# A change to a kernel

A Trainium2 kernel in raw Bass. Each change is traced through the code before it is run; then its result is given, and at the end why.

## The inputs

From the reference program:

~~~python
kernel_name = 'mk_cond_resid_d2_seqx_r8_9a8d7d'
~~~

The reference program's inputs, by name, type and shape:

~~~text
x: float32 [128, 32, 256]
itok_Bx257_0_4111: int32 [128, 257]
itok_B_37_3939: int32 [128]
itok_B_0_7: int32 [128]
fside_8xS_0: float32 [8, 32]
L0_cond_Wq: float32 [256, 256]
L0_cond_Wk: float32 [128, 256]
L0_cond_Wv: float32 [128, 256]
L0_cond_Wo: float32 [256, 256]
L0_cond_q_norm_scale: float32 [32]
L0_cond_k_norm_scale: float32 [32]
L0_cond_k_blocks: float32 [4112, 4, 16, 32]
L0_cond_v_blocks: float32 [4112, 4, 16, 32]
L1_cond_weights: float32 [8, 32, 32]
~~~

## The kernel

This version passes the check below. Parts that the changes do not touch are left out, as marked.

~~~python
from contextlib import ExitStack
import concourse.bass as bass
from concourse import mybir
ALU = mybir.AluOpType
ACT = mybir.ActivationFunctionType
AX = mybir.AxisListType.X
F32 = mybir.dt.float32
BF16 = mybir.dt.bfloat16
I32 = mybir.dt.int32
I16 = mybir.dt.int16
P = 128
B, T, D = 128, 32, 256
G, M, HD = 4, 2, 32
HALF = HD // 2
GH = G * HD
BLOCK = 16
NBLK = 257
CBLK = 16 * NBLK
WINDOW = 128
TILES = B * T // P
SEEN_AT = 7
K_SCATTERS, Q_SCATTERS = 14, 5
BT = P // T
ROW = 2 * GH
PAIR = 2
NR = 80
WIN = PAIR * NR
NSUB = 8
NW = 3
JW = WINDOW // BLOCK + 3
RB = BLOCK // PAIR
RING = 8
LAG = 1
GT = 4
NGRP = TILES // GT
SCALE = float(D) ** -0.5
EPS = 1e-6
BIG = 2.0 ** 100
MISS = 131072.0
MAGIC = 12582912.0
INV2PI = 0.15915494309189535
TWO_PI = (6.28125, 0.00193500518798828125, 3.019915981956753e-07)
HALF_PI = 1.5707963267948966
PI_IN = 3.1415925
CONST_COLS = [("iota", NBLK), ("upos", WIN), ("inv", HALF), ("jwin", JW), ("tcol", 1), ("batch", 1), ("oprow", RB), ("eps", 1),
              ("ident", P), ("dmask", T), ("blk1", P), ("bdm", BT), ("earlier", 5 * P)]
CO = {}
NCONST = 0
# ... lines 49 to 51 left out
def attention_kernel(nc, xT, x, table, p0, p0T, subj, wkvT, wqT, woT, qs, ks, cache, wsub, consts, sel4, out):
    blk_dram = nc.dram_tensor("block_scratch", [B, JW], F32, kind="Internal").ap()
    ws_dram = nc.dram_tensor("subject_scratch", [B, HD * (HD + 1)], F32, kind="Internal").ap()
    merged = nc.dram_tensor("merged_blocks", [B * NW * BLOCK, ROW], F32, kind="Internal").ap()
    mask_dram = nc.dram_tensor("mask_scratch", [TILES, T, BT, WIN], BF16, kind="Internal").ap()
    with ExitStack() as ctx:
        def sb(name, shape, dt=F32):
            return ctx.enter_context(nc.sbuf_tensor(name, shape, dt))
        def sem(name):
            return ctx.enter_context(nc.semaphore(name))
        bank = [ctx.enter_context(nc.psum_tensor(f"bank{i}", [P, 512], F32)) for i in range(8)]
# ... lines 63 to 95 left out
        gidx = sb("gidx", [NR, 2, B], I32)
        gcur = [sb(f"gcur{i}", [NR, 2, BT], I32) for i in range(2)]
# ... lines 98 to 115 left out
        mask = [sb(f"mask{i}", [P, BT, WIN], BF16) for i in range(2)]
# ... lines 117 to 132 left out
        kT, sm, pr = ([tflat[:, (2 * a + i) * 2 * WIN:(2 * a + i + 1) * 2 * WIN].rearrange("p (m w) -> p m w", m=2)
                       for i in range(2)] for a in range(3))
        nmax = [sb(f"nmax{i}", [P, M]) for i in range(2)]
        pT = [sb(f"pT{i}", [P, PAIR, M, P]) for i in range(2)]
        rsum = [sb(f"rsum{i}", [P, BT * M]) for i in range(2)]
# ... lines 138 to 145 left out
        def c(name):
            return cst[:, CO[name][0]:CO[name][1]]
# ... lines 148 to 161 left out
        mask_in = [sem(f"mask_in{i}") for i in range(2)]
# ... lines 163 to 199 left out
        win_in = [sem(f"win_in{i}") for i in range(RING)]
        gcur_done = sem("gcur_done")
        pool_passed = sem("pool_passed")
        dve_passed = sem("dve_passed")
        kt_ps = sem("kt_ps")
        kt_done = sem("kt_done")
        s_done = sem("s_done")
        sm_done = sem("sm_done")
        exp_done = sem("exp_done")
        pt_ps = sem("pt_ps")
        pt_done = sem("pt_done")
        pv_done = sem("pv_done")
        rinv_done = sem("rinv_done")
# ... lines 213 to 226 left out
        proj_bank = [(bank[a], bank[a + 1]) for a in (0, 2, 6)]
        def alone(eng, sem_):
            eng.sem_inc(sem_, 1)
        def sizes(cnt):
            heads = G if cnt < NGRP else 2 * G
            return cnt % 2, "k" if cnt < NGRP else "q", heads, GT * heads * HD, cnt % NGRP
        def rope_a(eng, cnt):
            k, w, heads, n, grp = sizes(cnt)
            eng.wait_ge(nrm_done, cnt + 1)
            if cnt >= 2:
                eng.wait_ge(rope_done, cnt - 1)
            a = nrm[:, k, 0:n].rearrange("p (t h d) -> p t h d", t=GT, h=heads)
            cc = ccss[w][0][:, grp * GT:(grp + 1) * GT, :].rearrange("p t (o d) -> p t o d", o=1)\
                .broadcast_to([P, GT, heads, HD])
            eng.tensor_tensor(ra[:, k, 0:n].rearrange("p (t h d) -> p t h d", t=GT, h=heads), a, cc, ALU.mult)\
                .then_inc(ra_done, 1)
        def runs(emit):
            def driver(eng):
                emit(0, True, False)
                with eng.Fori(1, B // 8 - 1) as it:
                    emit(it, False, False)
                emit(B // 8 - 1, False, True)
            return driver
        @block.sync
        def _(sp):
            sp.dma_start(tab_i[:, :], table).then_inc(idx_in, 16)
            sp.dma_start(p0_i[:, 0:1], p0.rearrange("(b o) -> b o", o=1)).then_inc(idx_in, 16)
            sp.dma_start(subj_i[:, :], subj.rearrange("(b o) -> b o", o=1)).then_inc(subj_in, 16)
            sp.dma_start(cst[:, :], consts).then_inc(cst_in, 16)
            def load_xt(grp):
                sp.dma_start(qT[:, grp * GT:(grp + 1) * GT, :, :], xT[:, grp * GT:(grp + 1) * GT, :, :]).then_inc(xt_in[grp], 16)
            load_xt(0)
            load_xt(1)
            sp.wait_ge(blk_rdy, 1)
            sp.dma_start(blk_dram, blkw[:, :]).then_inc(blk_stored, 16)
            sp.wait_ge(blk_stored, 16)
            sp.dma_start(wrow[:, :, :].rearrange("p b j -> p (b j)"),
                         blk_dram.rearrange("b j -> (b j)").partition_broadcast(P)).then_inc(wrow_in, 16)
            for grp in range(2, 6):
                load_xt(grp)
            sp.wait_ge(ws_got, 16)
            sp.dma_start(ws_dram, wall).then_inc(ws_stored, 16)
            sp.wait_ge(ws_stored, 16)
            for q in range(BT):
                sp.dma_start(wsg[q * HD:(q + 1) * HD, :, :],
                             ws_dram.rearrange("(i q) (c e) -> q c i e", q=BT, c=HD)[q]).then_inc(ws_in, 16)
            sp.wait_ge(blk_out[0], 16)
            for grp in range(6, NGRP):
                load_xt(grp)
            sp.wait_ge(mask_out, 16 * BT)
            def load_mask(tile, k):
                for g in range(G):
                    sp.dma_start(mask[k][g * T:(g + 1) * T, :, :].rearrange("t q w -> t (q w)"),
                                 mask_dram[bass.ds(tile, 1), :, :, :].rearrange("i t q w -> (i t) (q w)"))\
                        .then_inc(mask_in[k], 16)
            def load_x(tile, k):
                sp.dma_start(xin[k][:, :], x[bass.ts(tile, P), :]).then_inc(x_in[k], 16)
            def step(it, first, last_):
                for k in range(2):
                    tile = it * 2 + k
                    if not last_:
                        sp.wait_ge(sm_done, tile * 4 + 4)
                        load_mask(tile + 2, k)
                        sp.wait_ge(x1_done, tile + 1)
                        load_x(tile + 2, k)
                    sp.wait_ge(ob_done, tile + 1)
                    sp.dma_start(out[bass.ts(tile, P), :], ob[k][:, :]).then_inc(o_out[k], 16)
            for k in range(2):
                load_mask(k, k)
                load_x(k, k)
            runs(step)(sp)
            for k in range(2):
                sp.wait_ge(o_out[k], 16 * (TILES // 2))
        @block.gpsimd
        def _(pool):
            pool.wait_ge(subj_in, 16)
            pool.indirect_dma_start(wall, None, wsub, bass.IndirectOffsetOnAxis(ap=subj_i[:, :], axis=0),
                                    bounds_check=NSUB - 1, oob_is_err=False).then_inc(ws_got, 16)
            for i in range(2):
                pool.memset(qbd[i][:, :, :, :], 0.0).then_inc(zeroed, 1)
# ... lines 307 to 309 left out
            def fetch_blocks(i, w):
                pool.indirect_dma_start(blk_st[i], None, cache.rearrange("(r a) c -> r (a c)", a=BLOCK),
                                        bass.IndirectOffsetOnAxis(ap=blk_i[:, w:w + 1], axis=0),
                                        bounds_check=CBLK - 1, oob_is_err=False).then_inc(blk_in[i], 16)
            def store_blocks(i, w):
                pool.wait_ge(blk_in[i], 16)
                pool.dma_start(merged.rearrange("(b w o) c -> b w (o c)", w=NW, o=BLOCK)[:, w, :], blk_st[i])\
                    .then_inc(blk_out[w], 16)
# ... lines 318 to 322 left out
            def tables(w, sc_):
                cc, ss = ccss[w]
                lo_b, hi_b = (sc_[:, h * HALF:(h + 1) * HALF].rearrange("p (o d) -> p o d", o=1)
                              .broadcast_to([P, TILES, HALF]) for h in range(2))
                pool.tensor_tensor(cc[:, :, 0:HALF], cs[:, :, :], lo_b, ALU.mult)
                pool.tensor_tensor(cc[:, :, HALF:HD], cs[:, :, :], hi_b, ALU.mult)
                pool.tensor_tensor(ss[:, :, 0:HALF], minus_sn[:, :, :], hi_b, ALU.mult)
                pool.tensor_tensor(ss[:, :, HALF:HD], sn[:, :, :], lo_b, ALU.mult).then_inc(rope_rdy, 1)
# ... lines 331 to 336 left out
            def scatter(i):
                if i % GT == 0:
                    pool.wait_ge(rope_done, i // GT + 1)
                    pool.wait_ge(vcopy, 2 * (i // GT) + 2)
                pool.indirect_dma_start(merged, bass.IndirectOffsetOnAxis(ap=sidx[:, i:i + 1], axis=0), kvn[:, i, :], None,
                                        bounds_check=B * NW * BLOCK - 1, oob_is_err=False).then_inc(scat, 16)
            for w in range(NW):
                pool.wait_ge(blk_out[w], 16)
# ... lines 345 to 353 left out
            def gather_old(index, k):
                pool.indirect_dma_start(kv[k][0:NR, :, :, :].rearrange("p a b c -> p (a b c)"), None,
                                        cache.rearrange("(r a) c -> r (a c)", a=PAIR),
                                        bass.IndirectOffsetOnAxis(ap=index, axis=0),
                                        bounds_check=CBLK * RB - 1, oob_is_err=False).then_inc(old_in[k], 16)
            def gather_new(index, k):
                pool.indirect_dma_start(kv[k][0:NR, :, :, :].rearrange("p a b c -> p (a b c)"), None,
                                        merged.rearrange("(r a) c -> r (a c)", a=PAIR),
                                        bass.IndirectOffsetOnAxis(ap=index, axis=0),
                                        bounds_check=B * NW * RB - 1, oob_is_err=False).then_inc(win_in[k], 16)
            pool.wait_ge(gidx_rdy, 1)
            pool.wait_ge(zeroed, 8)
# ... lines 366 to 368 left out
            for n in range(RING - LAG):
                pool.wait_ge(old_in[n], 16)
                gather_new(gidx[:, 1, n:n + 1], n)
                if n + 4 < RING:
                    gather_old(gidx[:, 0, n + 4:n + 5], n + 4)
            def step(it, first, last_):
                for k in range(2):
                    tile = it * 2 + k
                    if not last_:
                        pool.wait_ge(gcur_done, tile + 1)
                    for j in range(4):
                        if not last_:
                            pool.wait_ge(pv_done, tile * 4 + (j + 1))
                            alone(pool, pool_passed)
                            gather_old(gcur[k][:, 0, j:j + 1], 4 * k + j)
                        if last_ and (k == 1 or j >= LAG):
                            continue
                        kn, jn = (k, j - LAG) if j >= LAG else (1 - k, j + 4 - LAG)
                        pool.wait_ge(old_in[4 * kn + jn], 16 * (it + (1 if kn > k else 2)))
                        alone(pool, pool_passed)
                        gather_new(gidx[:, 1, 4 + jn:5 + jn] if first and kn > k else gcur[kn][:, 1, jn:jn + 1], 4 * kn + jn)
            runs(step)(pool)
        @block.scalar
        def _(act):
            act.dma_start(small_i[:, 0, :], p0T).then_inc(small_in, 16)
            act.dma_start(sel4_sb[:, :], sel4).then_inc(small_in, 16)
            act.dma_start(wkv[:, :, :], wkvT.rearrange("(c p) n -> p c n", p=P)).then_inc(w_in, 16)
            act.dma_start(wq[:, :, :], wqT.rearrange("(c p) n -> p c n", p=P)).then_inc(w_in, 16)
            act.dma_start(wo[:, :, :], woT.rearrange("(m p) n -> p m n", p=P)).then_inc(w_in, 16)
            act.dma_start(qs_sb[:, :], qs.partition_broadcast(P)).then_inc(w_in, 16)
            act.dma_start(ks_sb[:, :], ks.partition_broadcast(P)).then_inc(w_in, 16)
            u2 = c("upos").rearrange("p (e n) -> p e n", e=PAIR)
            NLOW = WINDOW // PAIR
            def masks(tiles):
                for i in tiles:
                    nc.scalar.activation(mrow[:, i, :, 0:NLOW], u2[:, :, 0:NLOW], ACT.Relu, bias=lo[:, i:i + 1], scale=-BIG)
                    nc.scalar.activation(mrow[:, i, :, NLOW:NR], u2[:, :, NLOW:NR], ACT.Relu, bias=hi[:, i:i + 1], scale=BIG)\
                        .then_inc(mrow_rdy, 1)
            def store_masks():
                act.wait_ge(mrow_rdy, TILES)
                for q in range(BT):
                    act.dma_start(mask_dram[:, :, q, :].rearrange("i t w -> t i w"),
                                  mrow[q * T:(q + 1) * T, :, :, :].rearrange("p i e n -> p i (e n)")).then_inc(mask_out, 16)
            act.wait_ge(cst_in, 16)
            act.wait_ge(bounds_rdy, 1)
            masks(range(0, 8))
            act.wait_ge(ang_rdy, 1)
            nc.scalar.activation(sn[:, :, :], red[:, :, :], ACT.Sin).then_inc(sin_done, 1)
            act.wait_ge(ang_rdy, 2)
            nc.scalar.activation(cs[:, :, :], kk[:, :, :], ACT.Sin).then_inc(sin_done, 1)
            nc.scalar.activation(minus_sn[:, :, :], red[:, :, :], ACT.Sin, scale=-1.0).then_inc(sin_done, 1)
            def root(grp_cnt, k, n):
                act.wait_ge(ss_done, grp_cnt + 1)
                nc.scalar.activation(rms[:, k, 0:n], ssum[:, k, 0:n], ACT.Sqrt, bias=c("eps"), scale=1.0 / HD)\
                    .then_inc(rms_done, 1)
            def squares(cnt):
                k = cnt % 2
                for h in range(2):
                    act.wait_ge(proj_done, cnt * 2 + (h + 1))
                    if h == 0 and cnt >= 2:
                        act.wait_ge(ss_done, cnt - 1)
                    ps = proj_bank[cnt % 3][h]
                    src = ps[:, :].rearrange("p (t n) -> p t n", t=2)
                    if cnt == SEEN_AT // GT and h == 0:
                        act.wait_ge(found_ps, 1)
                    if cnt < NGRP:
                        nc.scalar.activation(sq[:, k, h * 2 * GH:(h + 1) * 2 * GH].rearrange("p (t n) -> p t n", t=2),
                                             src[:, :, 0:GH], ACT.Square).then_inc(sq_done, 1)
                        nc.scalar.activation(kvn[:, slice(cnt * GT + 2 * h, cnt * GT + 2 * h + 2), GH:ROW], src[:, :, GH:2 * GH], ACT.Copy)\
                            .then_inc(vcopy, 1)
                    else:
                        nc.scalar.activation(sq[:, k, h * 4 * GH:(h + 1) * 4 * GH], ps[:, :], ACT.Square)\
                            .then_inc(sq_done, 1)
            def evac(grp):
                for h in range(2):
                    act.wait_ge(qt_ps, 2 * grp + h + 1)
                    nc.scalar.activation(qT[:, slice(grp * GT + 2 * h, grp * GT + 2 * h + 2), :, :].rearrange("p t m q -> p (t m q)"),
                                         bank[4 + h][:, :], ACT.Copy).then_inc(qt_done, 1)
            def clear_kv(i):
                act.wait_ge(blk_out[1], 16)
                act.wait_ge(blk_out[2], 16)
                zero = c("iota")[64:P, 0:1].broadcast_to([P - 64, RING // 4 * PAIR * ROW])
                nc.scalar.activation(kv_all[64:P, i * RING // 4:(i + 1) * RING // 4, :, :, :].rearrange("p r a b c -> p (r a b c)"),
                                     zero, ACT.Copy).then_inc(zeroed, 1)
            squares(0)
            squares(1)
            masks(range(8, 14))
            for cnt in range(2 * NGRP):
                if cnt >= 2:
                    squares(cnt)
                if cnt < 6:
                    masks(range(14 + 3 * cnt, 17 + 3 * cnt))
                elif cnt == 6:
                    store_masks()
                if 8 <= cnt < 12:
                    clear_kv(cnt - 8)
                root(cnt, cnt % 2, GT * G if cnt < NGRP else GT * 2 * G)
                if cnt >= NGRP + 3:
                    evac(cnt - NGRP - 3)
            for grp in range(NGRP - 3, NGRP):
                evac(grp)
            def kt_evac(m, k):
                act.wait_ge(kt_ps, m + 1)
                nc.scalar.activation(kT[k][:, :, :].rearrange("p b (e n) -> p (b e) n", e=PAIR),
                                     bank[4][:, :].rearrange("p (b n) -> p b n", b=4)[:, :, 0:NR],
                                     ACT.Copy).then_inc(kt_done, 1)
            def make_qbd(tile, k, g):
                nc.scalar.activation(qbd[k][g * HD:(g + 1) * HD, :, :, g * T:(g + 1) * T],
                                     qT[g * HD:(g + 1) * HD, bass.ds(tile, 1), :, :].rearrange(
                                         "p o m (q t) -> p (o q) m t", q=BT), ACT.Copy, scale=-1.0).then_inc(qbd_done, 1)
            act.wait_ge(zeroed, 8)
            act.wait_ge(qt_done, NB1)
            for g in range(G):
                make_qbd(0, 0, g)
            kt_evac(0, 0)
            def step(it, first, last_):
                for j in range(8):
                    n = it * 8 + j
                    b2 = j % 2
                    act.wait_ge(sm_done, n + 1)
                    if not (first and j < 2):
                        act.wait_ge(pt_ps, n - 1)
                    if j % 4 == 0 and not first:
                        act.wait_ge(rinv_done, it * 2 + (j // 4 - 1))
                    for m in range(M):
                        col = (j % 4) * M + m
                        ins = nc.scalar.activation(pr[b2][:, m, :], sm[b2][:, m, :], ACT.Exp,
                                                   bias=nmax[b2][:, m:m + 1], scale=-1.0,
                                                   accum_out=rsum[j // 4][:, col:col + 1])
                    ins.then_inc(exp_done, 1)
                    if j % 2 == 0 and not (last_ and j == 6):
                        if not (first and j == 0):
                            act.wait_ge(s_done, n)
                        kt_evac(it * 4 + (j // 2 + 1), (j // 2 + 1) % 2)
                    if not (last_ and j >= 4):
                        if j % 4 == 0 and not (first and j == 0):
                            act.wait_ge(s_done, n)
                        for g in ((0,), (1, 2), (3,), ())[j % 4]:
                            make_qbd(it * 2 + (j // 4 + 1), (j // 4 + 1) % 2, g)
            runs(step)(act)
        @block.vector
        def _(dve):
            n_chain = [0]
            def link(ins):
                n_chain[0] += 1
                ins.then_inc(chain, 1)
                dve.wait_ge(chain, n_chain[0])
            V = nc.vector
            dve.wait_ge(small_in, 32)
            link(V.tensor_scalar(small_i[:, 1, :], small_i[:, 0, :], 1, None, ALU.bitwise_and))
            V.tensor_copy(small[:, :, :], small_i[:, :, :]).then_inc(small_rdy, 1)
            dve.wait_ge(idx_in, 32)
            V.tensor_copy(tab[:, :], tab_i[:, :])
            V.tensor_scalar(p0_i[:, 1:2], p0_i[:, 0:1], 4, None, ALU.arith_shift_right)
            link(V.tensor_scalar(p0_i[:, 2:3], p0_i[:, 0:1], BLOCK - 1, None, ALU.bitwise_and))
            V.tensor_copy(pra[:, 0:1], p0_i[:, 2:3])
            V.tensor_copy(pra[:, 1:2], p0_i[:, 1:2])
            link(V.tensor_scalar(p0_i[:, 0:1], p0_i[:, 2:3], 1, None, ALU.add))
            link(V.tensor_scalar(p0_i[:, 0:1], p0_i[:, 0:1], 1, None, ALU.arith_shift_right))
            V.tensor_copy(pra[:, 2:3], p0_i[:, 0:1])
            dve.wait_ge(cst_in, 16)
            link(V.tensor_scalar(slot[:, :], c("jwin"), pra[:, 1:2], 0.0, ALU.add, ALU.max))
            link(V.tensor_scalar(slot[:, :], slot[:, :], float(NBLK - 1), None, ALU.min))
            for j in range(JW):
                link(V.scalar_tensor_tensor(junk[:, :], c("iota"), slot[:, j:j + 1], tab[:, :], ALU.is_equal, ALU.mult,
                                            accum_out=blkw[:, j:j + 1]))
            V.tensor_copy(blk_i[:, :], blkw[:, JW - NW:JW]).then_inc(blk_rdy, 1)
            dve.wait_ge(small_ps, 1)
            ps = bank[4]
            V.tensor_scalar(pos[:, :], ps[:, 0:TILES], c("tcol"), None, ALU.add)
            link(V.tensor_scalar(par[:, :], ps[:, TILES:2 * TILES], 1.0, None, ALU.mult))
            link(V.scalar_tensor_tensor(nlo[:, :], ps[:, 0:TILES], -128.0, par[:, :], ALU.add, ALU.add))
            V.tensor_scalar(nlo2[:, :], par[:, :], c("tcol"), -1.0, ALU.subtract, ALU.add)
            link(V.tensor_scalar(hi[:, :], par[:, :], -1.0, c("tcol"), ALU.mult, ALU.add))
            V.tensor_scalar(hi[:, :], hi[:, :], 128.0, -BIG, ALU.add, ALU.mult)
            link(V.tensor_tensor(nlo[:, :], nlo[:, :], nlo2[:, :], ALU.min))
            link(V.tensor_scalar(lo[:, :], nlo[:, :], -BIG, None, ALU.mult))
            dve.sem_inc(bounds_rdy, 1)
# ... lines 547 to 549 left out
            def reduced(dest, shift):
                link(V.tensor_scalar(kk[:, :, :], ang[:, :, :], INV2PI, shift / (2 * 3.141592653589793), ALU.mult, ALU.add))
                link(V.tensor_scalar(kk[:, :, :], kk[:, :, :], MAGIC, None, ALU.add))
                link(V.tensor_scalar(kk[:, :, :], kk[:, :, :], MAGIC, None, ALU.subtract))
                link(V.scalar_tensor_tensor(dest[:, :, :], kk[:, :, :], -TWO_PI[0], ang[:, :, :], ALU.mult, ALU.add))
                link(V.scalar_tensor_tensor(dest[:, :, :], kk[:, :, :], -TWO_PI[1], dest[:, :, :], ALU.mult, ALU.add))
                link(V.scalar_tensor_tensor(dest[:, :, :], kk[:, :, :], -TWO_PI[2], dest[:, :, :], ALU.mult, ALU.add))
# ... lines 557 to 560 left out
            link(V.tensor_scalar(cs[:, :, :], cs[:, :, :], HALF_PI, PI_IN, ALU.add, ALU.min))
            V.tensor_scalar(kk[:, :, :], cs[:, :, :], -PI_IN, None, ALU.max).then_inc(ang_rdy, 1)
            dve.wait_ge(w_in, 80)
            for sc_ in (qs_sb, ks_sb):
# ... lines 565 to 626 left out
            def sums(cnt):
                k, _, heads, n, grp = sizes(cnt)
                dve.wait_ge(sq_done, 2 * cnt + 2)
                V.tensor_reduce(ssum[:, k, 0:GT * heads], sq[:, k, 0:n].rearrange("p (a d) -> p a d", d=HD), AX, ALU.add)\
                    .then_inc(ss_done, 1)
            def invert(cnt):
                k, _, heads, _, _ = sizes(cnt)
                dve.wait_ge(rms_done, cnt + 1)
                V.reciprocal(rin[:, k, 0:GT * heads], rms[:, k, 0:GT * heads]).then_inc(rin_done, 1)
            def norm(cnt):
                k, _, heads, n, grp = sizes(cnt)
                dve.wait_ge(rin_done, cnt + 1)
                for h in range(2):
                    src = proj_bank[cnt % 3][h][:, :].rearrange("p (t a d) -> p t a d", t=2, d=HD)[:, :, 0:heads, :]
                    rv = rin[:, k, h * 2 * heads:(h + 1) * 2 * heads].rearrange("p (t a o) -> p t a o", t=2, o=1)\
                        .broadcast_to([P, 2, heads, HD])
                    ins = V.tensor_tensor(nrm[:, k, h * n // 2:(h + 1) * n // 2].rearrange("p (t a d) -> p t a d", t=2, d=HD),
                                          src, rv, ALU.mult)
                ins.then_inc(nrm_done, 1)
            def rope_b(cnt):
                k, w, heads, n, grp = sizes(cnt)
                if grp == 0:
                    dve.wait_ge(rope_rdy, 1 + cnt // NGRP)
                dve.wait_ge(nrm_done, cnt + 1)
                v4 = nrm[:, k, 0:n].rearrange("p (t a d) -> p t a d", t=GT, d=HD)
                o4 = rb[:, k, 0:n].rearrange("p (t a d) -> p t a d", t=GT, d=HD)
                ss = ccss[w][1][:, grp * GT:(grp + 1) * GT, :].rearrange("p t (o d) -> p t o d", o=1)
                for h in range(2):
                    ins = V.tensor_tensor(o4[:, :, :, h * HALF:(h + 1) * HALF], v4[:, :, :, (1 - h) * HALF:(2 - h) * HALF],
                                          ss[:, :, :, h * HALF:(h + 1) * HALF].broadcast_to([P, GT, heads, HALF]), ALU.mult)
                ins.then_inc(rb_done, 1)
            def roped(cnt):
                k, _, heads, n, grp = sizes(cnt)
                dve.wait_ge(rb_done, cnt + 1)
                dve.wait_ge(ra_done, cnt + 1)
                if cnt < NGRP:
                    dest = kvn[:, grp * GT:(grp + 1) * GT, 0:GH]
                else:
                    if grp >= 2:
                        dve.wait_ge(qt_ps, 2 * grp - 2)
                    dest = qr[:, k, :, :, :].rearrange("p t m q -> p t (m q)")
                V.tensor_tensor(dest, ra[:, k, 0:n].rearrange("p (t n) -> p t n", t=GT),
                                rb[:, k, 0:n].rearrange("p (t n) -> p t n", t=GT), ALU.add).then_inc(rope_done, 1)
            dve.wait_ge(blk_out[0], 16)
            sums(0)
            for cnt in range(2 * NGRP):
# ... lines 673 to 683 left out
                if cnt == 0:
                    dve.wait_ge(dst_ps, 1)
                    V.tensor_copy(sidx[:, :], bank[5][:, 128:128 + TILES]).then_inc(sidx_rdy, 1)
                elif cnt == 4:
                    gather_rows()
                elif cnt == 8:
                    dve.wait_ge(rows_ps, 1)
                    V.tensor_copy(gidx[:, :, :].rearrange("p s b -> p (s b)"), bank[4][0:NR, 0:2 * B]).then_inc(gidx_rdy, 1)
            roped(2 * NGRP - 1)
            def pt_evac(n, k, free):
                dve.wait_ge(pt_ps, n + 1)
                if free is not None:
                    dve.wait_ge(pv_done, free)
                V.tensor_copy(pT[k][0:NR, :, :, :].rearrange("p e m q -> p (e m q)"), bank[2 + k][0:NR, :])\
                    .then_inc(pt_done, 1)
            def diag(tile, k):
                dve.wait_ge(exp_done, tile * 4 + 4)
                V.reciprocal(rinv[:, :], rsum[k][:, :]).then_inc(rinv_done, 1)
                dve.wait_ge(rinv_done, tile + 1)
                V.tensor_tensor(rdiag[:, :, :], c("dmask").rearrange("p (o t) -> p o t", o=1).broadcast_to([P, BT * M, T]),
                                rinv[:, :].rearrange("p (n o) -> p n o", o=1).broadcast_to([P, BT * M, T]), ALU.mult)\
                    .then_inc(rdiag_done, 1)
            def rbc_copy(tile):
                dve.wait_ge(pv_done, tile * 4 + 4)
                dve.wait_ge(r_done, tile + 1)
                V.tensor_copy(rbc[:, :, :].rearrange("p a t -> p (a t)"), bank[5][:, 256:512]).then_inc(rbc_done, 1)
            def normed(tile, k, wait_wo):
                rbc_copy(tile)
                dve.wait_ge(rbc_done, tile + 1)
                if wait_wo:
                    dve.wait_ge(wo_done, tile)
                V.tensor_tensor(oT[:, :, :, :].rearrange("p m b t -> p b m t"),
                                bank[5][:, 0:256].rearrange("p (b m t) -> p b m t", b=BT, m=M),
                                rbc[:, :, :].rearrange("p (b m) t -> p b m t", b=BT), ALU.mult).then_inc(on_done, 1)
            def residual(tile, k, it2):
                dve.wait_ge(wo_done, tile + 1)
                dve.wait_ge(x_in[k], it2)
                V.tensor_tensor(x1[k][:, :], bank[6][:, 0:D], xin[k][:, :], ALU.add).then_inc(x1_done, 1)
            def result(tile, k, stored):
                dve.wait_ge(l1_done, tile + 1)
                if stored is not None:
                    dve.wait_ge(o_out[k], stored)
                V.scalar_tensor_tensor(ob[k][:, :], bank[7][:, 0:D], wsg[:, bass.ds(tile, 1), HD:HD + 1].rearrange("p o d -> p (o d)"),
                                       x1[k][:, :], ALU.add, ALU.add).then_inc(ob_done, 1)
            def step(it, first, last_):
                for j in range(8):
                    n = it * 8 + j
                    b2 = j % 2
                    if j % 4 == 0:
                        dve.wait_ge(mask_in[j // 4], it * 64 + 64)
                    dve.wait_ge(s_done, n + 1)
                    if not (first and j < 2):
                        dve.wait_ge(exp_done, n - 1)
                    alone(dve, dve_passed)
                    for m in range(M):
                        ins = V.tensor_tensor_reduce(out=sm[b2][:, m, :], in0=bank[b2][:, m * WIN:(m + 1) * WIN],
                                                     in1=mask[j // 4][:, j % 4, :],
                                                     scale=SCALE, scalar=3.0e38, op0=ALU.add, op1=ALU.min,
                                                     accum_out=nmax[b2][:, m:m + 1])
                    ins.then_inc(sm_done, 1)
                    if j % 4 == 1 and not last_:
                        for q in range(BT):
                            dve.wait_ge(win_in[j - 1 + q], 16 * (it + 1))
                        alone(dve, dve_passed)
                        V.tensor_copy(gcur[j // 4][:, :, :], gidx[:, :, bass.ds(it * 8 + (4 * (j // 4) + RING), 4)])\
                            .then_inc(gcur_done, 1)
                    tl = it * 2 + (j // 4 - 1)
                    tk = (j // 4 + 1) % 2
                    tail = not (first and j < 4)
                    if j % 4 == 0 and tail:
                        diag(tl, tk)
                        make_wbd(tl, tk, not (isinstance(it, int) and tl <= 1))
                    if not (first and j == 0):
                        pt_evac(n - 1, (j - 1) % 2, None if first and j <= 2 else n - 2)
                    if not tail or j % 4 == 0:
                        continue
                    if j % 4 == 1:
                        normed(tl, tk, not (first and j < 8 and j // 4 == 1))
                    elif j % 4 == 2:
                        residual(tl, tk, 16 * (it + 1) if j > 4 else 16 * it)
                    else:
                        result(tl, tk, None if first else (16 * it if j > 4 else 16 * (it - 1)) if not isinstance(it, int)
                               else max(0, 16 * it if j > 4 else 16 * (it - 1)) or None)
            def make_wbd(tile, k, used):
                if used:
                    dve.wait_ge(l1_done, tile - 1)
                w = wsg[:, bass.ds(tile, 1), 0:HD].broadcast_to([P, BT, HD])
                m = c("bdm").rearrange("p (q o) -> p q o", o=1).broadcast_to([P, BT, HD])
                V.tensor_tensor(wbd[k][:, :, :], w, m, ALU.mult).then_inc(wbd_done, 1)
            dve.wait_ge(zeroed, 8)
            dve.wait_ge(ws_in, 16 * BT)
            step(0, True, False)
            step(1, False, False)
            with dve.Fori(2, B // 8 - 1) as it:
                step(it, False, False)
            step(B // 8 - 1, False, True)
            tl = TILES - 1
            diag(tl, 1)
            pt_evac(B - 1, 1, B - 2)
            make_wbd(tl, 1, True)
            normed(tl, 1, True)
            residual(tl, 1, 16 * (TILES // 2))
            result(tl, 1, 16 * (TILES // 2 - 1))
        @block.tensor
        def _(pe):
            mm = nc.tensor.matmul
            pe.wait_ge(small_rdy, 1)
            mm(bank[4][:, 0:2 * TILES], sel4_sb[:, :], small[:, :, :].rearrange("q a i -> q (a i)"),
               start=True, stop=True).then_inc(small_ps, 1)
            pe.wait_ge(w_in, 80)
            def project(cnt):
                w = wkv if cnt < NGRP else wq
                pe.wait_ge(xt_in[cnt % NGRP], 16)
                if cnt >= 3:
                    pe.wait_ge(nrm_done, cnt - 2)
                    pe.wait_ge(vcopy, 2 * min(cnt - 2, NGRP))
                    pe.wait_ge(sq_done, 2 * (cnt - 2))
                for h in range(2):
                    for t2 in range(2):
                        for c_ in range(2):
                            ins = mm(proj_bank[cnt % 3][h][:, t2 * 2 * GH:(t2 + 1) * 2 * GH],
                                     qT[:, cnt % NGRP * GT + 2 * h + t2, c_, :], w[:, c_, :],
                                     start=(c_ == 0), stop=(c_ == 1))
                    ins.then_inc(proj_done, 1)
            def q_transposes(grp, k):
                pe.wait_ge(rope_done, NGRP + grp + 1)
                for h in range(2):
                    if grp >= 1:
                        pe.wait_ge(qt_done, 2 * grp - 1 + h)
                    for t2 in range(2):
                        for m in range(M):
                            ins = nc.tensor.transpose(bank[4 + h][:, (t2 * M + m) * P:(t2 * M + m + 1) * P],
                                                      qr[:, k, 2 * h + t2, m, :], ident)
                    ins.then_inc(qt_ps, 1)
# ... lines 818 to 820 left out
            for w in range(NW):
                for w2 in range(NW):
                    ins = mm(bank[5][:, w * (BLOCK + 1):(w + 1) * (BLOCK + 1)], same[:, w2, w, :], cover[:, w2, :],
                             start=(w2 == 0), stop=(w2 == NW - 1))
            ins.then_inc(lost_ps, 1)
            pe.wait_ge(names_rdy, 1)
            pe.wait_ge(seen_rdy, 1)
            for j in range(JW):
                for w2 in range(NW):
                    ins = mm(bank[4][:, 128 + 3 * j:131 + 3 * j], seen[:, w2, j, :], names[:, w2, :],
                             start=(w2 == 0), stop=(w2 == NW - 1))
            ins.then_inc(found_ps, 1)
# ... lines 833 to 846 left out
            for grp in range(NGRP - 3, NGRP):
                q_transposes(grp, grp % 2)
            def keys_t(slots, landed, free):
                if free is not None:
                    pe.wait_ge(kt_done, free)
                for i, s in enumerate(slots):
                    pe.wait_ge(win_in[s], landed)
                    for e in range(PAIR):
                        ins = nc.tensor.transpose(bank[4][:, (i * PAIR + e) * P:(i * PAIR + e + 1) * P],
                                                  kv[s][:, e, 0, :], ident)
                ins.then_inc(kt_ps, 1)
            def scores(j, n, pair, tile, free):
                pe.wait_ge(kt_done, pair + 1)
                pe.wait_ge(qbd_done, tile * G + G)
                if free is not None:
                    pe.wait_ge(sm_done, free)
                for m in range(M):
                    ins = mm(bank[j % 2][:, m * WIN:(m + 1) * WIN], qbd[(j // 4) % 2][:, j % 4, m, :],
                             kT[(j // 2) % 2][:, j % 2, :], start=True, stop=True)
                ins.then_inc(s_done, 1)
            def pv(n, j, free):
                k = j % 2
                pe.wait_ge(pt_done, n)
                if free is not None:
                    pe.wait_ge(on_done, free)
                for e in range(PAIR):
                    for g in range(G):
                        ins = mm(bank[5][g * HD:(g + 1) * HD, (j % 4) * 64:(j % 4) * 64 + 64],
                                 kv[j][:, e, 1, g * HD:(g + 1) * HD], pT[k][:, e, :, g * T:(g + 1) * T],
                                 start=(e == 0), stop=(e == PAIR - 1))
                ins.then_inc(pv_done, 1)
            def recips(tile, free):
                pe.wait_ge(rdiag_done, tile + 1)
                if free:
                    pe.wait_ge(on_done, tile)
                mm(bank[5][:, 256:512], c("blk1"), rdiag[:, :, :].rearrange("p a t -> p (a t)"),
                   start=True, stop=True).then_inc(r_done, 1)
            def out_proj(tile, free):
                pe.wait_ge(on_done, tile + 1)
                if free:
                    pe.wait_ge(x1_done, tile)
                for m in range(M):
                    ins = mm(bank[6][:, 0:D], oT[:, m, :, :].rearrange("p b t -> p (b t)"), wo[:, m, :],
                             start=(m == 0), stop=(m == M - 1))
                ins.then_inc(wo_done, 1)
            def subject(tile, k, free):
                pe.wait_ge(x1_done, tile + 1)
                pe.wait_ge(wbd_done, tile + 1)
                if free:
                    pe.wait_ge(ob_done, tile)
                mm(bank[7][:, 0:D], wbd[k][:, :, :].rearrange("p a b -> p (a b)"), x1[k][:, :],
                   start=True, stop=True).then_inc(l1_done, 1)
            pe.wait_ge(qt_done, NB1)
            pe.wait_ge(zeroed, 8)
            keys_t((0, 1), 16, None)
            scores(0, 0, 0, 0, None)
            def step(it, first, last_):
                for j in range(8):
                    n = it * 8 + j
                    tl = it * 2 + (j // 4 - 1)
                    tk = (j // 4 + 1) % 2
                    tail = not (first and j < 4)
                    if j % 4 != 1 and not (first and j == 0):
                        pv(n, (j - 1) % 8, None)
                    if not (last_ and j == 7):
                        scores((j + 1) % 8, n + 1, it * 4 + (j + 1) // 2, it * 2 + (j + 1) // 4, None if first and j < 1 else n)
                    pe.wait_ge(exp_done, n + 1)
                    if not (first and j < 2):
                        pe.wait_ge(pt_done, n - 1)
                    for e in range(PAIR):
                        for m in range(M):
                            ins = nc.tensor.transpose(bank[2 + j % 2][0:NR, (e * M + m) * P:(e * M + m + 1) * P],
                                                      pr[j % 2][:, m, e * NR:(e + 1) * NR], ident)
                    ins.then_inc(pt_ps, 1)
                    if j % 2 == 0 and not (last_ and j == 6):
                        keys_t(((j + 2) % 8, (j + 3) % 8), 16 * (it + 1) if j < 6 else 16 * (it + 2), it * 4 + (j // 2 + 1))
                    if tail and j % 4 == 0:
                        recips(tl, not (first and j == 4))
                    if j % 4 == 1:
                        pv(n, (j - 1) % 8, tl + 1 if tail else None)
                    if tail and j % 4 == 1:
                        out_proj(tl, not (first and j == 5))
                    if tail and j % 4 == 2:
                        subject(tl, tk, not (first and j == 6))
            runs(step)(pe)
            tl = TILES - 1
            recips(tl, True)
            pv(B, 7, None)
            out_proj(tl, True)
            subject(tl, 1, True)
def host_constants():
    import numpy as np
    v = {}
    p = np.arange(P)
    v["iota"] = np.tile(np.arange(NBLK), (P, 1))
    v["upos"] = np.tile((np.arange(PAIR)[:, None] + PAIR * np.arange(NR)[None, :]).ravel(), (P, 1))
    freq = np.float32(1) / np.power(np.float32(10000), np.arange(HALF, dtype=np.float32) / np.float32(HALF))
    v["inv"] = np.tile(freq, (P, 1))
    v["jwin"] = np.tile(np.arange(JW) - WINDOW // BLOCK, (P, 1))
    v["tcol"] = (p % T)[:, None]
    v["batch"] = p[:, None]
    v["oprow"] = np.tile(np.arange(RB), (P, 1))
    v["eps"] = np.full((P, 1), EPS)
    v["ident"] = np.eye(P)
    v["dmask"] = (p % T)[:, None] == np.arange(T)[None, :]
    v["blk1"] = (p // T)[:, None] == (p // HD)[None, :]
    v["bdm"] = (p // T)[:, None] == np.arange(BT)[None, :]
    v["earlier"] = np.concatenate([p[None, :] <= p[:, None]] * 2 + [p[None, :] < p[:, None]] * 3, axis=1)
    consts = np.concatenate([np.asarray(v[n], np.float32) for n, _ in CONST_COLS], axis=1)
    sel4 = (np.arange(BT)[:, None] == (p // T)[None, :]).astype(np.float32)
    return np.ascontiguousarray(consts), sel4
def kernel(x, itok_Bx257_0_4111, itok_B_37_3939, itok_B_0_7, fside_8xS_0, L0_cond_Wq, L0_cond_Wk, L0_cond_Wv,
# ... lines 959 to 973 left out
    ins = {
        "xT": xf.reshape(TILES, P, 2, P).transpose(3, 0, 2, 1), "x": xf, "table": a(itok_Bx257_0_4111), "p0": a(itok_B_37_3939),
        "p0T": a(itok_B_37_3939).reshape(TILES, BT).T, "subj": a(itok_B_0_7),
        "wkvT": wkv, "wqT": wq, "woT": wo, "qs": a(L0_cond_q_norm_scale), "ks": a(L0_cond_k_norm_scale),
        "cache": cache, "wsub": wsub, "consts": consts, "sel4": sel4,
    }
    nc = bacc.Bacc("TRN2", target_bir_lowering=False, num_devices=1)
    arrays, args = {}, []
    for name, v in ins.items():
        v = np.ascontiguousarray(v)
        arrays[f"in_{name}"] = v
        args.append(nc.dram_tensor(f"in_{name}", v.shape, mybir.dt.from_np(v.dtype), kind="ExternalInput").ap())
    out = nc.dram_tensor("out", (B * T, D), F32, kind="ExternalOutput").ap()
# ... lines 987 to 990 left out
~~~

## The check

Each version is built for the chip and then run in the instruction-level simulator with its race detector on. The run must end, and the outputs must be finite and agree with the reference within bounds. A version can fail by a data race, a semaphore race, a deadlock, NaN or inf, wrong values, a read of memory that it has not written, or a refusal by the build. The simulator fills memory that was never written with NaN and refuses most reads of bytes that still belong to an earlier tile.

## Change 1, to the kernel above

~~~diff
--- before.py
+++ after.py
@@ -478,33 +478,38 @@
                                          "p o m (q t) -> p (o q) m t", q=BT), ACT.Copy, scale=-1.0).then_inc(qbd_done, 1)
             act.wait_ge(zeroed, 8)
             act.wait_ge(qt_done, NB1)
+            def exps(n, j, waits):
+                act.wait_ge(sm_done, n + 1)
+                if waits:
+                    act.wait_ge(pt_ps, n - 1)
+                for m in range(M):
+                    col = (j % 4) * M + m
+                    ins = nc.scalar.activation(pr[j % 2][:, m, :], sm[j % 2][:, m, :], ACT.Exp,
+                                               bias=nmax[j % 2][:, m:m + 1], scale=-1.0,
+                                               accum_out=rsum[j // 4][:, col:col + 1])
+                ins.then_inc(exp_done, 1)
             for g in range(G):
                 make_qbd(0, 0, g)
+            for g in range(2):
+                make_qbd(1, 1, g)
             kt_evac(0, 0)
+            exps(0, 0, False)
             def step(it, first, last_):
                 for j in range(8):
                     n = it * 8 + j
-                    b2 = j % 2
-                    act.wait_ge(sm_done, n + 1)
-                    if not (first and j < 2):
-                        act.wait_ge(pt_ps, n - 1)
-                    if j % 4 == 0 and not first:
-                        act.wait_ge(rinv_done, it * 2 + (j // 4 - 1))
-                    for m in range(M):
-                        col = (j % 4) * M + m
-                        ins = nc.scalar.activation(pr[b2][:, m, :], sm[b2][:, m, :], ACT.Exp,
-                                                   bias=nmax[b2][:, m:m + 1], scale=-1.0,
-                                                   accum_out=rsum[j // 4][:, col:col + 1])
-                    ins.then_inc(exp_done, 1)
                     if j % 2 == 0 and not (last_ and j == 6):
                         if not (first and j == 0):
                             act.wait_ge(s_done, n)
                         kt_evac(it * 4 + (j // 2 + 1), (j // 2 + 1) % 2)
-                    if not (last_ and j >= 4):
-                        if j % 4 == 0 and not (first and j == 0):
-                            act.wait_ge(s_done, n)
-                        for g in ((0,), (1, 2), (3,), ())[j % 4]:
-                            make_qbd(it * 2 + (j // 4 + 1), (j // 4 + 1) % 2, g)
+                    if not (last_ and j == 7):
+                        if j % 4 == 3 and not (first and j == 3):
+                            act.wait_ge(rinv_done, it * 2 + (j // 4))
+                        exps(n + 1, (j + 1) % 8, not (first and j == 0))
+                    ahead = j // 4 + (2 if j % 4 >= 2 else 1)
+                    if not (last_ and ahead >= 2):
+                        if j % 4 == 2:
+                            act.wait_ge(s_done, n + 2)
+                        make_qbd(it * 2 + ahead, ahead % 2, (j + 2) % 4)
             runs(step)(act)
         @block.vector
         def _(dve):
@@ -725,45 +730,42 @@
                     dve.wait_ge(o_out[k], stored)
                 V.scalar_tensor_tensor(ob[k][:, :], bank[7][:, 0:D], wsg[:, bass.ds(tile, 1), HD:HD + 1].rearrange("p o d -> p (o d)"),
                                        x1[k][:, :], ALU.add, ALU.add).then_inc(ob_done, 1)
+            def masked(n, j, tile_loads, waits):
+                if tile_loads is not None:
+                    dve.wait_ge(mask_in[j // 4], tile_loads)
+                dve.wait_ge(s_done, n + 1)
+                if waits:
+                    dve.wait_ge(exp_done, n - 1)
+                alone(dve, dve_passed)
+                for m in range(M):
+                    ins = V.tensor_tensor_reduce(out=sm[j % 2][:, m, :], in0=bank[j % 2][:, m * WIN:(m + 1) * WIN],
+                                                 in1=mask[j // 4][:, j % 4, :],
+                                                 scale=SCALE, scalar=3.0e38, op0=ALU.add, op1=ALU.min,
+                                                 accum_out=nmax[j % 2][:, m:m + 1])
+                ins.then_inc(sm_done, 1)
             def step(it, first, last_):
                 for j in range(8):
                     n = it * 8 + j
-                    b2 = j % 2
-                    if j % 4 == 0:
-                        dve.wait_ge(mask_in[j // 4], it * 64 + 64)
-                    dve.wait_ge(s_done, n + 1)
-                    if not (first and j < 2):
-                        dve.wait_ge(exp_done, n - 1)
-                    alone(dve, dve_passed)
-                    for m in range(M):
-                        ins = V.tensor_tensor_reduce(out=sm[b2][:, m, :], in0=bank[b2][:, m * WIN:(m + 1) * WIN],
-                                                     in1=mask[j // 4][:, j % 4, :],
-                                                     scale=SCALE, scalar=3.0e38, op0=ALU.add, op1=ALU.min,
-                                                     accum_out=nmax[b2][:, m:m + 1])
-                    ins.then_inc(sm_done, 1)
-                    if j % 4 == 1 and not last_:
-                        for q in range(BT):
-                            dve.wait_ge(win_in[j - 1 + q], 16 * (it + 1))
-                        alone(dve, dve_passed)
-                        V.tensor_copy(gcur[j // 4][:, :, :], gidx[:, :, bass.ds(it * 8 + (4 * (j // 4) + RING), 4)])\
-                            .then_inc(gcur_done, 1)
                     tl = it * 2 + (j // 4 - 1)
                     tk = (j // 4 + 1) % 2
                     tail = not (first and j < 4)
-                    if j % 4 == 0 and tail:
-                        diag(tl, tk)
+                    if not (last_ and j == 7):
+                        masked(n + 1, (j + 1) % 8, (it * 64 + 64 if j == 3 else it * 64 + 128) if j % 4 == 3 else None,
+                               not (first and j == 0))
+                    if j % 4 == 1 and not last_:
+                        V.tensor_copy(gcur[j // 4][:, :, :], gidx[:, :, bass.ds(it * 8 + (4 * (j // 4) + RING), 4)])\
+                            .then_inc(gcur_done, 1)
+                    pt_evac(n, j % 2, None if first and j <= 1 else n - 1)
+                    if j % 4 == 3:
+                        diag(tl + 1, j // 4)
+                    if tail and j % 4 == 0:
+                        normed(tl, tk, not (first and j == 4))
+                    if tail and j % 4 == 1:
                         make_wbd(tl, tk, not (isinstance(it, int) and tl <= 1))
-                    if not (first and j == 0):
-                        pt_evac(n - 1, (j - 1) % 2, None if first and j <= 2 else n - 2)
-                    if not tail or j % 4 == 0:
-                        continue
-                    if j % 4 == 1:
-                        normed(tl, tk, not (first and j < 8 and j // 4 == 1))
-                    elif j % 4 == 2:
+                    if tail and j % 4 == 2:
                         residual(tl, tk, 16 * (it + 1) if j > 4 else 16 * it)
-                    else:
-                        result(tl, tk, None if first else (16 * it if j > 4 else 16 * (it - 1)) if not isinstance(it, int)
-                               else max(0, 16 * it if j > 4 else 16 * (it - 1)) or None)
+                    if j % 4 == 0 and not (first and j == 0) and not (first and j == 4):
+                        result(tl - 1, 1 - tk, None if isinstance(it, int) and it < 2 else 16 * (it - 1))
             def make_wbd(tile, k, used):
                 if used:
                     dve.wait_ge(l1_done, tile - 1)
@@ -772,16 +774,16 @@
                 V.tensor_tensor(wbd[k][:, :, :], w, m, ALU.mult).then_inc(wbd_done, 1)
             dve.wait_ge(zeroed, 8)
             dve.wait_ge(ws_in, 16 * BT)
+            masked(0, 0, 64, False)
             step(0, True, False)
             step(1, False, False)
             with dve.Fori(2, B // 8 - 1) as it:
                 step(it, False, False)
             step(B // 8 - 1, False, True)
             tl = TILES - 1
-            diag(tl, 1)
-            pt_evac(B - 1, 1, B - 2)
+            result(tl - 1, 0, 16 * (TILES // 2 - 1))
+            normed(tl, 1, True)
             make_wbd(tl, 1, True)
-            normed(tl, 1, True)
             residual(tl, 1, 16 * (TILES // 2))
             result(tl, 1, 16 * (TILES // 2 - 1))
         @block.tensor
@@ -899,17 +901,13 @@
             pe.wait_ge(qt_done, NB1)
             pe.wait_ge(zeroed, 8)
             keys_t((0, 1), 16, None)
-            scores(0, 0, 0, 0, None)
+            for n in range(2):
+                scores(n, n, 0, 0, None)
             def step(it, first, last_):
                 for j in range(8):
                     n = it * 8 + j
-                    tl = it * 2 + (j // 4 - 1)
-                    tk = (j // 4 + 1) % 2
-                    tail = not (first and j < 4)
-                    if j % 4 != 1 and not (first and j == 0):
-                        pv(n, (j - 1) % 8, None)
-                    if not (last_ and j == 7):
-                        scores((j + 1) % 8, n + 1, it * 4 + (j + 1) // 2, it * 2 + (j + 1) // 4, None if first and j < 1 else n)
+                    if j % 2 == 0 and not (last_ and j == 6):
+                        keys_t(((j + 2) % 8, (j + 3) % 8), 16 * (it + 1) if j < 6 else 16 * (it + 2), it * 4 + (j // 2 + 1))
                     pe.wait_ge(exp_done, n + 1)
                     if not (first and j < 2):
                         pe.wait_ge(pt_done, n - 1)
@@ -918,19 +916,21 @@
                             ins = nc.tensor.transpose(bank[2 + j % 2][0:NR, (e * M + m) * P:(e * M + m + 1) * P],
                                                       pr[j % 2][:, m, e * NR:(e + 1) * NR], ident)
                     ins.then_inc(pt_ps, 1)
-                    if j % 2 == 0 and not (last_ and j == 6):
-                        keys_t(((j + 2) % 8, (j + 3) % 8), 16 * (it + 1) if j < 6 else 16 * (it + 2), it * 4 + (j // 2 + 1))
-                    if tail and j % 4 == 0:
-                        recips(tl, not (first and j == 4))
-                    if j % 4 == 1:
-                        pv(n, (j - 1) % 8, tl + 1 if tail else None)
+                    tl = it * 2 + (j // 4 - 1)
+                    tk = (j // 4 + 1) % 2
+                    tail = not (first and j < 4)
+                    if not (first and j == 0):
+                        pv(n, (j - 1) % 8, tl + 1 if tail and j % 4 == 1 else None)
+                    if not (last_ and j >= 6):
+                        scores((j + 2) % 8, n + 2, it * 4 + (j + 2) // 2, it * 2 + (j + 2) // 4, n + 1)
                     if tail and j % 4 == 1:
                         out_proj(tl, not (first and j == 5))
-                    if tail and j % 4 == 2:
-                        subject(tl, tk, not (first and j == 6))
+                    if j % 4 == 3:
+                        if tail:
+                            subject(tl, tk, not (first and j == 7))
+                        recips(tl + 1, tail)
             runs(step)(pe)
             tl = TILES - 1
-            recips(tl, True)
             pv(B, 7, None)
             out_proj(tl, True)
             subject(tl, 1, True)
~~~

### Trace

1. The hunks in diff order.
- ACT prelude: adds `exps`, `make_qbd(1, 1, g)` for g 0,1 and `exps(0, 0, False)`. Touches qbd[1], pr, sm, nmax, rsum, exp_done, qbd_done.
- ACT step: `kt_evac` first, then `exps(n + 1)`, then one `make_qbd` per j. Waits on s_done, rinv_done and pt_ps are renumbered.
- DVE: `masked` runs one window ahead. The win_in waits and one `alone` before the gcur copy go. pt_evac, diag, normed, make_wbd, residual and result move (bank 0-3, 5, 6, 7, rinv, rdiag, rbc, x1, ob).
- DVE prelude and tail: `masked(0, 0, 64, False)`, and result(30) first in the tail.
- PE: two scores in the prelude, keys_t first, then the transposes, pv, scores two ahead, out_proj, subject and recips at j%4==3 (banks 0-7).

2. Constants: TILES=32, NGRP=8, 128 windows, and `it` runs 0..15. NB1's definition is left out. ACT wrote qT itself, and the old code read every tile behind this one wait.

3. Can scores(1) hit bank 1 while projection readers remain? cnt=15 uses `proj_bank[0]`, banks 0 and 1. The last q_transposes waits `rope_done, NGRP + grp + 1` = 16, which follows norm(15), which follows rms and the squares. PE issues that before scores. Closed.

4. Banks 0/1 in steady state. PE n runs `scores(..., n + 2, ..., n + 1)`, so it waits sm_done n+1. That is masked(n), the last reader of bank n%2. First trip: scores(2) waits sm_done 1; last: j=5 of it=15 gives scores(127), and `not (last_ and j >= 6)` stops there. masked(n+1) waits s_done n+2, supplied by PE n-1. Both sides match.

5. sm and nmax: masked(w) waits exp_done w-1, i.e. exps(w-2). Only w=0,1 skip it. pr: exps(w) waits pt_ps w-1, the transpose of w-2, and only 0,1 skip it. Counts hold.

6. kT: ACT at n=2 evacuates pair 2 into kT[0] after s_done 2 (scores 0,1). n=4: pair 3, s_done 4. n=6: pair 4, s_done 6. Middle, it=5, j=0: pair 21 into kT[1], s_done 40, while pair 19 was read by windows 38,39. Bank 4: keys_t at j=6 waits kt_done 4it+4, given by the evacuation at ACT j=4. No overlap is left.

7. Does qbd get overwritten while scores two ahead read it? Tile 1: g 0,1 in the prelude, g=2 at j=0, g=3 at j=1, so qbd_done is 8 before scores(4) at PE j=2. Tile 2: j=2 waits `s_done, n + 2` = 4, all of tile 0's scores, then g=0; j=3,4,5 give 1,2,3 and qbd_done 12, needed by scores(8) at PE j=6. Tile 3 begins at j=6 after s_done 8 and ends at j=1 of the next trip. In it=15, ahead=1 completes tile 31 at j=0,1; ahead=2 is skipped. Each g is written once per tile.

8. rsum: exps(8it+4) waits rinv_done 2it, the reciprocal of tile 2it-1. exps(8it+8) waits 2it+1, of tile 2it. The single skip is window 4, the first use of rsum[1]. diag(T) at DVE n=4T+3 waits exp_done 4T+4, and exps(4T+3) was issued at ACT n=4T+2.

9. The removed win_in waits: can the copy into gcur[0] overtake an index read by a gather? At j=1 of trip it, the last reader is gather_new into slot 3, round it. The copy now follows masked(8it+2), which waits s_done 8it+3. PE issued that score after keys_t(2,3), with `pe.wait_ge(win_in[s], landed)` at 16(it+1); slots 0,1 came earlier. At j=5, masked(8it+6) needs s_done 8it+7, behind keys_t(6,7), so slots 4..7 have landed. gather_old's index reads ended before pool passed old_in. The masked window moved by one, which makes the removed waits implied. The removed `alone` served only those waits. No race there.

10. Do gathers still arrive without a cycle? Slot 7 of round it is issued by pool at k=0,j=0 after gcur_done 2it+1 and pv_done 8it+1. DVE j=1 and PE j=1 give both, and PE needs it at j=4. Slots 0,1 of round it+1 follow pv_done 8it+2 and +3, needed at j=6. Slot 3 follows pv_done 8(it-1)+5, needed at j=0. Overwriting kv still waits the pv that read it.

11. pT and banks 2/3: pt_evac(n) waits pv_done n-1 (window n-2); the skip covers n=0,1. Transposes wait pt_done n-1, the evacuation of n-2. pv(n) waits pt_done n, supplied by DVE n-1, whose masked(n) needs no PE work later than the score of PE n-2.

12. Bank 5. recips(T) is issued at n=4T+3, now before the last pv of the tile. The Trainium skill's PSUM page says `start` clears bits, not data, over bank and quadrants. Each pv opens and closes its own group per quadrant, so none is open across recips, and earlier columns keep their data. recips waits on_done T, so DVE is not reading tile T-1. rbc_copy(T) waits pv_done 4T+4 and r_done T+1. The next write, at j%4==1, waits on_done T+1. T=0: recips(0, False), r_done 1; pv_done 4 at n=4; normed; pv(5) waits on_done 1. No collision.

13. rdiag is single: diag(T+1) at n=4T+7 follows rbc_copy(T), which saw r_done T+1. rbc's rewrite waits pv_done of a tile whose first pv waited on_done. oT: normed(T) waits wo_done T except T=0.

14. Tail stages. out_proj(t) at PE 4t+5 waits x1_done t; residual(t) is at DVE 4t+6. subject(t) at PE 4t+7 waits x1_done t+1, wbd_done t+1 and ob_done t. result(t) is at DVE 4t+8, before subject(t+1). x1[k] is rewritten at 4t+14, after result(t). wbd: make_wbd(2) waits l1_done 1, and subject(0) ran at n=7. Bank 6 and 7 counts close.

15. result arguments: it=1,j=0 gives tile 0, k=0; j=4 tile 1, k=1, no store wait. it=2,j=0: tile 2 waits o_out[0] 16. it=15: tiles 28 and 29 wait 224, and tile 27 and earlier are 14 stores per buffer, since 28 follows 26 (14 stores). The tail's 30 and 31 wait 240, 15 stores. Correct.

16. SP cycle? Mask for tile T is needed at DVE n=4T-1. Its load follows sm_done 4T-4 and ob_done T-2, and result(T-3) is at n=4T-4. T=2: mask_in[0] 128, loaded after sm_done 4. T=30: 14*64+128=1024. T=31: 15*64+64=1024, 16 loads of 64. x_in: j=6 16(it+1), j=2 16it. No partial counts mix, since each reload waits the earlier read.

17. Drain of the last trip: PE j=7 does subject(30), then recips(31), needing diag(31) at DVE j=7, which runs with masked skipped. pt_evac(127) is also there. DVE: result(30) on l1_done 31, normed(31) on pv_done 128, then wbd, residual, result. PE: pv(128), out_proj(31), subject(31) waiting ob_done 31. No cycle.

18. No fault found. The riskiest access is the gcur overwrite without win_in waits, closed by `dve.wait_ge(s_done, n + 1)` inside masked together with keys_t's win_in wait. Next is recips before the last pv, closed by on_done and the PSUM rule. The forecast is a pass, with small doubt from left-out lines.

Verdict before the run: it passes the check (chance of passing: 92 in 100).

### Result

The version passed the check.

## Why change 1 passed

A near version deadlocked:

~~~text
DeadlockException: Deadlock detected!
simulate(): machine quiescent with 5 timeline(s) still parked — deadlock:
  Core 0: DVE waits for SP, SP waits for DVE.
  The program has branches, so an instruction said to be still to come may never run.
  Core 0: DVE is stuck at I-3144 (FusedRegOps, just before kernel.py:731): o_out0 (Sem201) is 16 and must be >= 32. SP I-144 (DMACopy, kernel.py:293) would add 16, but comes 1 instruction after I-3122, where SP is stuck; 1 more instruction would add to it.
[cut]
~~~

From that version to this one:

~~~diff
--- before.py
+++ after.py
@@ -766,6 +766,5 @@
                         residual(tl, tk, 16 * (it + 1) if j > 4 else 16 * it)
                     if j % 4 == 0 and not (first and j == 0) and not (first and j == 4):
-                        result(tl - 1, 1 - tk, None if first else 16 * it if not isinstance(it, int)
-                               else max(0, 16 * (it - 1)) or None)
+                        result(tl - 1, 1 - tk, None if isinstance(it, int) and it < 2 else 16 * (it - 1))
             def make_wbd(tile, k, used):
                 if used:
~~~

The delayed `result` is the place most easily broken. At j=0 it handles tile 2it-2 and at j=4 tile 2it-1, so before it writes `ob[k]`, exactly it-1 stores from that buffer can have been issued. The line that keeps it right is `result(tl - 1, 1 - tk, None if isinstance(it, int) and it < 2 else 16 * (it - 1))`. At it=2, j=0 it waits for 16, tile 0's store. At it=15 it waits for 224, the 14th store.

The near version gave the dynamic loop `16 * it if not isinstance(it, int)`. Its first looped trip, it=2, asked for 32 before tile 2's result existed. The message prints this: "o_out0 (Sem201) is 16 and must be >= 32", with SP's `DMACopy` that would add 16 still to come. By the code, SP stores tile 2 only after `sp.wait_ge(ob_done, tile + 1)`, and DVE reaches that increment only past its own wait.

The rule comes from the code: a wait may count only stores whose data can be produced without getting past that wait. 16(it-1) is also enough, because it covers the last store from the same buffer. The dropped `win_in` waits are implied: `masked(n + 1)` at j=1 needs s_done 8it+3, and PE issues that score behind `keys_t` on slots 2 and 3.

The trace in hindsight. The forecast was right. Step 15 decided it: tile 2 waits for 16, tiles 28 and 29 for 224 (14 stores), and the tail for 240 (15 stores). The near run's 16 against 32 at it=2 bears that count out. Steps 9 and 12 close the other real risks, the `gcur` overwrite and `recips` before the tile's last `pv`. Step 2 rested on the left-out definition of `NB1`, and step 9's reason for the dropped `alone(dve, dve_passed)` was a guess, as its purpose is not printed. The pass settles both for the simulator only. A chip run is not run.

To carry over. When a software-pipelined stage is moved to a later trip, recount every buffer-reuse wait for the tile it now handles, in the unrolled trips, the first looped trip and the tail. The count must cover the buffer's previous store and no store that depends on the waiting instruction.
